# A change to a kernel

A Trainium2 kernel in raw Bass. Each change is traced through the code before it is run; then its result is given, and at the end why.

## The inputs

The reference program's inputs, by name, type and shape:

~~~text
x: float32 [16, 512, 128]
adj: float32 [512, 512]
L0_gnn_W1: float32 [128, 256]
L0_gnn_W2: float32 [256, 512]
L0_gnn_W3: float32 [512, 128]
L0_ffn_Wq_pk: float32 [128, 1024]
L0_ffn_pk_keys: float32 [2, 128, 8, 64]
L0_ffn_Wq: float32 [128, 1024]
L0_ffn_keys_table: float32 [131072, 128]
L0_ffn_values_table: float32 [131072, 128]
L0_ffn_Wo: float32 [1024, 128]
L1_gnn_Wg0: float32 [128, 128]
L1_gnn_bg0: float32 [128]
L1_gnn_Wg1: float32 [128, 128]
L1_gnn_bg1: float32 [128]
L1_gnn_Wih: float32 [4, 512, 128]
L1_gnn_Whh: float32 [4, 512, 128]
L1_gnn_bih: float32 [4, 512]
L1_gnn_bhh: float32 [4, 512]
L1_ffn_W_fx: float32 [128, 512]
L1_ffn_b_fx: float32 [512]
L1_ffn_W_x: float32 [128, 512]
L1_ffn_b_x: float32 [512]
L1_ffn_W_slice: float32 [64, 64]
L1_ffn_b_slice: float32 [64]
L1_ffn_W_q: float32 [64, 64]
L1_ffn_W_k: float32 [64, 64]
L1_ffn_W_v: float32 [64, 64]
L1_ffn_W_out: float32 [512, 128]
L1_ffn_b_out: float32 [128]
L1_ffn_temperature: float32 [1, 8, 1, 1]
~~~

## The kernel

This version passes the check below. Parts that the changes do not touch are left out, as marked.

~~~python
from contextlib import ExitStack
import concourse.bass as bass
from concourse import mybir
F32 = mybir.dt.float32
U32 = mybir.dt.uint32
ALU = mybir.AluOpType
ACT = mybir.ActivationFunctionType
AX = mybir.AxisListType.X
P = 128
B, N, D = 16, 512, 128
T = N // P
H1, H2 = 256, 512
HEADS, DK, NKEYS, TOPK = 8, 64, 128, 16
NKV = NKEYS * NKEYS
SKIPS = 4
SH, SD, G = 8, 64, 64
POS = T * HEADS
UJ = 4
UNITS = TOPK // UJ
SLOTS = 8
# ... lines 21 to 23 left out
ATT_SCALE = float(D) ** -0.5
# ... lines 25 to 27 left out
for _i, _k, _n in ((0, 1, 16), (1, 1, 8), (2, 1, 5), (3, 1, 4), (4, 1, 3), (5, 3, 2), (8, 8, 1)):
    ROWS.append((_i, _k, _n, _at))
    _at += _k * _n
NC = _at
LSTM = [(1, 0, 0, 256), (1, 0, 256, 256)] + [(p, s, 0, N // p) for p in range(2, SKIPS + 1) for s in range(p)]
FRONT_AT = {"stats": 0, "z": 1, "Az": 3, "h1": 5, "Ah0": 8, "Ah1": 10, "h20": 13, "h21": 15, "h22": 17, "h23": 19,
            "P": 22, "y": 75, "z1": 77, "zT": 90}
POST_AT = {"wo": 67, "z": 68, "Uz": 69, "g1": 70, "Ug": 71, "g2": 72, "ht": 96, "z3": 97, "zT": 98, "lg0": 99,
           "lg1": 100, "lg2": 101, "lg3": 102, "Y": 104, "st": 106, "qk": 107, "v": 108, "sim": 109, "aT": 111,
           "vw": 112, "G": 113, "wT0": 114, "wT1": 115, "wT2": 116, "wT3": 117, "o": 119}
LSTM_AT = {74 + 2 * k: k for k in range(len(LSTM))}
# ... lines 39 to 45 stand in the diff
        self.index = {s: k for k, s in enumerate(steps)}
        assert len(self.index) == self.n
    def at(self, b, step):
        return b * self.n + self.index[step] + 1 + self.start
def wait_apart(engine, sem, value, passed):
    engine.wait_ge(sem, value)
    engine.sem_inc(passed, 1)
# ... lines 53 to 63 stand in the diff
POST_ACT = (["sd", "Uz", "g1", "Ug", "g2"] + [(k, u) for u in LSTM for k in ("gates", "tc")] + ["sd3", "zT"]
            + [("ex", t) for t in range(T)] + ["st", "q", "k", "v", "aex", "aT", "vw0", "vw1", "G"]
            + [("wT", t) for t in range(T)])
# ... lines 67 to 73 left out
def build(nc, x, adjT, w1, w2, w3, wqpkT, keysT, wq, table, wo, wg0, wg1, bg0, bg1, wihT, whhT, bih, bhh,
          wfx, bfx, wxT, bx, wsl, bsl, temp, wqs, wks, wvs, wout, bout, c_ident, c_mask, c_iota, c_ones, out):
    with ExitStack() as ctx:
        def sb(name, shape, dt=F32):
            return ctx.enter_context(nc.sbuf_tensor(name, shape, dt))
        def bank(name):
            return ctx.enter_context(nc.psum_tensor(name, [P, 512], F32))
        def sem(name):
            return ctx.enter_context(nc.semaphore(name))
        adj_s = sb("adj_s", [P, T, N])
        adj2_s = sb("adj2_s", [P, T, N])
        w1_s, w2_s, w3_s = sb("w1_s", [P, H1]), sb("w2_s", [P, 2, H2]), sb("w3_s", [P, 4, D])
        keymap = sb("keymap", [P, HEADS, 2, NKEYS])
        wq_s, wo_s = sb("wq_s", [P, HEADS, D]), sb("wo_s", [P, HEADS, D])
        wg0_s, wg1_s = sb("wg0_s", [P, D]), sb("wg1_s", [P, D])
        lw = sb("lw", [P, 2, 2, 4 * D])
        lbias, lbias2 = sb("lbias", [P, SKIPS, 4]), sb("lbias2", [P, SKIPS, 4])
        wfx_s, slmap = sb("wfx_s", [P, SH * SD]), sb("slmap", [P, SH * G])
        wqs_s, wks_s, wvs_s = (sb(n, [SD, SD]) for n in ("wqs_s", "wks_s", "wvs_s"))
# ... lines 93 to 95 left out
        slb_r, bout_r = rows[32:33, 0:512], rows[32:33, 512:512 + D]
        ra_r, bg0_r, bg1_r = rows[64:65, 0:512], rows[64:65, 512:512 + D], rows[64:65, 512 + D:512 + 2 * D]
        temp_s, tinv = sb("temp_s", [P, SH]), sb("tinv", [P, SH])
        ident, mask, iota, ones = sb("ident", [P, P]), sb("mask", [P, P]), sb("iota", [P, NC]), sb("ones", [P, P])
# ... lines 100 to 104 left out
        KT, V = sb("KT", [P, HEADS, N]), sb("V", [P, T, HEADS, D])
# ... lines 106 to 113 left out
        h12, ah = sb("h12", [P, 4, 512]), sb("ah", [P, 2, N])
        up, z = ah[:, 0, :], h12[:, 3, :].rearrange("p (t d) -> p t d", t=T)
        h1_s = h12[:, 0:2, :].rearrange("p a (b c) -> p (a b) c", b=2)
        x1, z1T = sb("x1", [P, T, D]), sb("z1T", [P, N])
        f_st, f_mv, f_sd, f_rs = (sb(n, s) for n, s in
                                  (("f_st", [P, T, 6]), ("f_mv", [P, T, 2]), ("f_sd", [P, T]), ("f_rs", [P, T])))
        KTa, Va = sb("KTa", [P, HEADS, 2 * P]), sb("Va", [P, 2, HEADS, D])
        x1a, z1Ta = sb("x1a", [P, T, D]), sb("z1Ta", [P, N])
# ... lines 122 to 127 stand in the diff
        s_mx, s_sm = sb("s_mx", [P, SH]), sb("s_sm", [P, 2, SH])
        left = qo[:, :, :].rearrange("p h n -> p (h n)")
        z2 = left[:, 0:512].rearrange("p (t d) -> p t d", t=T)
# ... lines 131 to 136 left out
        stT, qs, ks, vs = (left[0:SD, 512 * k:512 * (k + 1)] for k in (2, 3, 6, 7))
# ... lines 138 to 141 left out
        wqpk_u = spare[0:DK, 0:2048].rearrange("p (a f) -> p a f", a=2 * HEADS)
        keys_u = spare[0:DK, 2048:4096].rearrange("p (a k) -> p a k", a=2 * HEADS)
        wx_u = spare[0:SD, 4096:5120].rearrange("p (h f) -> p h f", h=SH)
# ... lines 145 to 151 stand in the diff
        setup_dve = sem("setup_dve")
        gathered = [sem(f"gathered{k}") for k in range(SLOTS)]
        slots_free, diags_made, pairs_out = sem("slots_free"), sem("diags_made"), sem("pairs_out")
        sims = sem("sims")
        wexp, winverted, wnorm = sem("wexp"), sem("winverted"), sem("wnorm")
        fpe, fact, fdve = (Signal(sem(n), s) for n, s in
# ... lines 158 to 182 stand in the diff
        def _(sp):
            def load_x(b, first=False):
                if not first:
                    sp.wait_ge(fdve.sem, fdve.at(b - 1, "x1"))
                sp.dma_start(x_s[:, :, :], x[b].rearrange("(t p) d -> p t d", p=P)).then_inc(x_in, 16)
            def store(b):
                sp.wait_ge(pdve.sem, pdve.at(b, "o"))
                sp.dma_start(out[b].rearrange("(t p) d -> p t d", p=P), x2[:, :, :]).then_inc(stored, 16)
            sp.sem_inc(stored, 16)
            def load_lstm(b):
                for p in range(1, SKIPS + 1):
                    if p > 2:
                        sp.wait_ge(ppe.sem, ppe.at(b, ("gates", LAST_OF[p - 2])))
                    else:
                        sp.wait_ge(ppe.sem, ppe.at(b - 1, ("gates", LAST_OF[p + 2])))
# ... lines 198 to 205 stand in the diff
                load_lstm(b - 1)
                store(b - 1)
            for b in (B - 2, B - 1):
                load_lstm(b)
                store(b)
# ... lines 211 to 218 stand in the diff
                    for u in range(UNITS):
                        slot = (UNITS * r + u) % SLOTS
                        wait_apart(pool, slots_free, m * (2 * HEADS * UNITS) + UNITS * r + u + 1, passed_pool)
# ... lines 222 to 226 left out
                                bounds_check=HEADS * NKV - 1, oob_is_err=False).then_inc(gathered[slot], 16)
        @block.tensor
# ... lines 229 to 235 stand in the diff
                    for p in range(2):
                        last = mm(A[h // 2 % 2][:, cols(2 * (h % 2) + p)], wqpk_u[:, p * HEADS + h, :],
                                  keys_u[:, p * HEADS + h, :], start=True, stop=True)
# ... lines 239 to 256 stand in the diff
                    for m in range(T):
                        last = mm(FA[:, :], z[:, m, :], adj2_s[:, m, :], start=(m == 0), stop=(m == T - 1))
                    last.then_inc(fpe.sem, 1)
                if at == FRONT_AT["h1"]:
                    pe.wait_ge(fact.sem, fact.at(b, "Az"))
                    for half, k in ((FB, "h1a"), (FA, "h1b")):
                        for t in range(2):
                            tt = t + 2 * (k == "h1b")
# ... lines 265 to 286 left out
                    pe.wait_ge(fact.sem, fact.at(b, "P"))
# ... lines 288 to 296 left out
            def similarities(b, t, p, first=False):
                if t >= T:
                    b, t = b + 1, t - T
                pair = b * (POS // 2) + (t * HEADS + p) // 2
                if t == 0 and p == 0:
                    pe.wait_ge(fact.sem, fact.at(b, "zT"))
                if not first:
                    pe.wait_ge(keys.sem, keys.at(pair - 1, "rep"))
                mm(S[:, :], z1T[:, cols(t)], keymap[:, p:p + 2, :, :].rearrange("p a b k -> p (a b k)"),
                   start=True, stop=True).then_inc(sims, 1)
            def weigh(b, p, u, first=False):
                unit = b * (POS * UNITS) + p * UNITS + u
                slot, use = (p * UNITS + u) % SLOTS, b * (POS * UNITS // SLOTS) + (p * UNITS + u) // SLOTS
                if u == 0 and not (first and p < 2):
                    pe.wait_ge(pairs_out, b * POS + p - 1)
                pe.wait_ge(diags_made, unit + 1)
                pe.wait_ge(gathered[slot], (use + 1) * (16 * UJ))
                for j in range(UJ):
                    st, en = (u == 0 and j == 0), (u == UNITS - 1 and j == UJ - 1)
                    mm(KV[p % 2][:, 0:P], ring[:, slot, j, 0:D], diag[:, u % 2, j, :], start=st, stop=en,
                       skip_group_check=True)
# ... lines 318 to 356 stand in the diff
                xs = hT[:, 0:(N // p) * p].rearrange("q (w p) -> q p w", p=p)[:, s, w0:w0 + n]
                if k == 0:
# ... lines 359 to 363 left out
                for gate in range(4):
                    to = A[gate // 2][:, (gate % 2) * 256:(gate % 2) * 256 + n]
                    last = mm(to, lw[:, p % 2, 0, cols(gate)], xs, start=True, stop=(s == 0))
# ... lines 367 to 378 stand in the diff
                    for m in range(T):
                        last = mm(AB[:, :], z2[:, m, :], adj_s[:, m, :], start=(m == 0), stop=(m == T - 1))
# ... lines 381 to 392 left out
                if at == POST_AT["g2"]:
                    pe.wait_ge(pact.sem, pact.at(b, "Ug"))
                    mm(AA[:, :], wg1_s[:, :], u2, start=True, stop=False)
                    mm(AA[:, :], bg1_r, ra_r, start=False, stop=True).then_inc(ppe.sem, 1)
# ... lines 397 to 413 left out
                            pe.wait_ge(pdve.sem, pdve.at(b, ("sb", t - 2)))
# ... lines 415 to 445 left out
                    wait_apart(pe, pdve.sem, pdve.at(b, "at"), passed_pe)
# ... lines 447 to 462 left out
                for t in range(T):
                    if at == POST_AT[f"wT{t}"]:
                        pe.wait_ge(pact.sem, pact.at(b, ("wT", t - 2) if t >= 2 else "G"))
# ... lines 466 to 475 left out
            def step(b, has_front=True, has_post=True, first=False):
                for p in range(POS):
# ... lines 478 to 483 stand in the diff
                            attend(b - 1, p - 1, "v")
                        if u == 2 and p % 2 and (p + 1 < POS - HEADS or has_front):
                            similarities(b, (p + 1) // HEADS + 1, (p + 1) % HEADS)
                        if has_post and u == 2 and p < 2 * HEADS:
# ... lines 488 to 493 stand in the diff
                            post(b - 1, at)
# ... lines 495 to 521 stand in the diff
            def evacuate(dst, src, chain, b, step_in, done, func=ACT.Copy):
                act.wait_ge(chain.sem, chain.at(b, step_in))
                af(dst, src, func).then_inc(done.sem, 1)
            def front(b, at, prologue=False):
                if at == FRONT_AT["z"]:
                    deviation(f_mv, f_sd, fdve.sem, fdve.at(b, "mv"), fact.sem)
                if at == FRONT_AT["Az"]:
                    evacuate(up, FA[:, :], fpe, b, "Az", fact)
                if at == FRONT_AT["h1"]:
                    evacuate(h1_s[:, 0:2, :].rearrange("p a b -> p (a b)"), FB[:, :], fpe, b, "h1a", fact, ACT.Relu)
                    evacuate(h1_s[:, 2:4, :].rearrange("p a b -> p (a b)"), FA[:, :], fpe, b, "h1b", fact, ACT.Relu)
                if at == FRONT_AT["Ah0"]:
                    evacuate(ah[:, 0, :], FB[:, :], fpe, b, "Ah0", fact)
                if at == FRONT_AT["Ah1"]:
                    evacuate(ah[:, 1, :], FA[:, :], fpe, b, "Ah1", fact)
                for c in range(4):
                    if at == FRONT_AT[f"h2{c}"]:
                        evacuate(h12[:, c, :], (FB, FA)[c % 2][:, :], fpe, b, f"h2{c}", fact, ACT.Relu)
                if at == FRONT_AT["P"]:
                    evacuate(up, FB[:, :], fpe, b, "P", fact)
                if at == FRONT_AT["z1"]:
                    deviation(f_mv, f_sd, fdve.sem, fdve.at(b, "mv1"), fact.sem)
                if at == FRONT_AT["zT"]:
                    if not prologue:
                        act.wait_ge(sims, b * (POS // 2))
                        act.wait_ge(x_copied.sem, x_copied.at(b - 1, "X"))
                    evacuate(z1T[:, :], FB[:, :], fpe, b, "zT", fact)
            def copy_kv(b):
                act.wait_ge(pairs_out, (b + 1) * POS)
                act.wait_ge(ppe.sem, ppe.at(b - 1, "o"))
                af(KTa[:, :, :], KT[:, :, 0:2 * P], ACT.Copy)
                af(Va[:, :, :, :].rearrange("p a h d -> p (a h d)"),
                   V[:, 0:2, :, :].rearrange("p a h d -> p (a h d)"), ACT.Copy).then_inc(kv_copied.sem, 1)
            def copy_x(b, first=False):
# ... lines 556 to 560 left out
                af(z1Ta[:, :], z1T[:, :], ACT.Copy).then_inc(x_copied.sem, 1)
            def weights(b, t, h):
                pair = b * (POS // 2) + (t * HEADS + h) // 2
                act.wait_ge(keys.sem, keys.at(pair, "neg"))
                for k in range(2):
                    last = af(wts[:, t % 2, h + k, :], fs[:, k, :], ACT.Exp, bias=neg[:, k, :],
                              accum_out=wsum[:, t % 2, h + k:h + k + 1])
                last.then_inc(wexp, 1)
            def diagonals(b, p, u, first=False):
                t, h = p // HEADS, p % HEADS
                if u == 0:
                    act.wait_ge(wnorm, b * (POS // 2) + p // 2 + 1)
                if not (first and p == 0 and u < 2):
                    act.wait_ge(slots_free, b * (POS * UNITS) + p * UNITS + u - 1 + SLOTS)
                for j in range(UJ):
# ... lines 576 to 598 stand in the diff
                act.wait_ge(ppe.sem, ppe.at(b, ("gates", u)))
                for gate in range(4):
                    last = af(gates[:, gate, 0:n], A[gate // 2][:, (gate % 2) * 256:(gate % 2) * 256 + n],
# ... lines 602 to 604 left out
                af(ctan[:, 0:n], cell[:, 0:n], ACT.Tanh).then_inc(pact.sem, 1)
            def post(b, at):
# ... lines 607 to 622 left out
                for t in range(T):
                    if at == POST_AT[f"lg{t}"]:
                        act.wait_ge(pdve.sem, pdve.at(b, ("sb", t)))
                        af(sw[:, t, :], lg, ACT.Exp).then_inc(pact.sem, 1)
# ... lines 627 to 633 left out
                if at == POST_AT["sim"]:
                    act.wait_ge(pdve.sem, pdve.at(b, "asb"))
                    af(sat, sat, ACT.Exp, scale=SLICE_SCALE).then_inc(pact.sem, 1)
# ... lines 637 to 647 left out
            def step(b, has_front=True, has_post=True, first=False, last=False):
                for p in range(POS):
                    if has_post and 1 <= p <= 2 * HEADS:
                        attend(b - 1, p - 1, "d")
                    for u in range(UNITS):
                        at = p * UNITS + u
                        if at + 1 < POS * UNITS:
# ... lines 655 to 660 stand in the diff
                            attend(b - 1, p - 1, "T")
                        if has_post and u == 1 and 1 <= p <= 2 * HEADS:
                            attend(b - 1, p - 1, "o")
                        if u == 1 and p % 2 and (p < POS - HEADS or has_front):
                            weights(b + 1 if p >= POS - HEADS else b, (p // HEADS + 1) % T, p % HEADS - 1)
                        if has_post and u == 2 and p < 2 * HEADS:
# ... lines 667 to 672 stand in the diff
                            post(b - 1, at)
# ... lines 674 to 692 stand in the diff
        def _(dve):
            tt, ts, tc, red = nc.vector.tensor_tensor, nc.vector.tensor_scalar, nc.vector.tensor_copy, nc.vector.tensor_reduce
            def wide(ap, axis, n):
                ap = ap.unsqueeze(axis)
                shape = list(ap.shape)
                shape[axis] = n
# ... lines 699 to 720 stand in the diff
                    last = nc.vector.bn_stats(st[:, t, :], src[:, t, :])
                last.then_inc(chain.sem, 1)
# ... lines 723 to 726 left out
            def normalise(dst, src, mv, sd, rs, chain, b, names):
                nc.vector.reciprocal(rs[:, :], sd[:, :]).then_inc(chain.sem, 1)
# ... lines 729 to 732 left out
            def front(b, at, first=False):
                if at == FRONT_AT["stats"]:
                    dve.wait_ge(x_in, 16 * (b + 1))
                    statistics(x_s, f_st, f_mv, fdve, b, ("st", "mv"))
                if at == FRONT_AT["z"]:
                    dve.wait_ge(fact.sem, fact.at(b, "sd"))
                    if not first:
                        dve.wait_ge(fpe.sem, fpe.at(b - 1, "zT"))
                    normalise(z, x_s, f_mv, f_sd, f_rs, fdve, b, ("st", "mv", "rs"))
                if at == FRONT_AT["y"]:
                    dve.wait_ge(fpe.sem, fpe.at(b, "y"))
                    if not first:
                        dve.wait_ge(x_copied.sem, x_copied.at(b - 1, "X"))
                    tt(x1[:, :, :], x_s[:, :, :], FA[:, :].rearrange("p (t d) -> p t d", t=T), ALU.add)\
                        .then_inc(fdve.sem, 1)
                    dve.wait_ge(fdve.sem, fdve.at(b, "x1"))
                    statistics(x1, f_st, f_mv, fdve, b, ("st1", "mv1"))
                if at == FRONT_AT["z1"]:
                    dve.wait_ge(fact.sem, fact.at(b, "sd1"))
                    normalise(z, x1, f_mv, f_sd, f_rs, fdve, b, ("st1", "mv1", "rs1"))
# ... lines 753 to 801 left out
            def pairs(b, t, h, first=False):
# ... lines 803 to 833 left out
                ts(neg[:, :, :], fs[:, :, 0:1], -1.0, None, ALU.mult).then_inc(K.sem, 1)
                after("cpos2")
                tc(fpf[:, :, :], fp[:, :, :]).then_inc(K.sem, 1)
            def rows_of(b, t, h, k):
# ... lines 838 to 842 left out
                tt(eq, wide(iota[:, :], 1, TOPK), wide(fpf[:, k, :], 2, NC), ALU.is_equal).then_inc(K.sem, 1)
                after(f"eq{k}")
                tt(eq, eq, wide(ci[:, k, :], 1, TOPK), ALU.mult).then_inc(K.sem, 1)
                after(f"sel{k}")
                with nc.allow_low_precision("one row number below 2^17 and zeros are summed, exact in float32"):
                    red(idx[:, t % 2, h + k, :], eq, AX, ALU.add).then_inc(K.sem, 1)
            def normalise_weights(b, t, h):
                pair = b * (POS // 2) + (t * HEADS + h) // 2
                dve.wait_ge(wexp, pair + 1)
                nc.vector.reciprocal(winv[:, t % 2, h:h + 2], wsum[:, t % 2, h:h + 2]).then_inc(winverted, 1)
                dve.wait_ge(winverted, pair + 1)
                w = wts[:, t % 2, h:h + 2, :]
                tt(w, w, wide(winv[:, t % 2, h:h + 2], 2, TOPK), ALU.mult).then_inc(wnorm, 1)
            def collect(b, p):
                t, h = p // HEADS, p % HEADS
# ... lines 858 to 878 stand in the diff
                gi, gf, gg, go = (gates[:, k, 0:n] for k in range(4))
                dve.wait_ge(pact.sem, pact.at(b, ("gates", u)))
                c, product = cell[:, 0:n], ig[:, 0:n]
                if s:
                    tt(c, c, gf, ALU.mult).then_inc(pdve.sem, 1)
                    tt(product, gi, gg, ALU.mult).then_inc(pdve.sem, 1)
                    dve.wait_ge(pdve.sem, pdve.at(b, ("ig", u)))
                    tt(c, c, product, ALU.add).then_inc(pdve.sem, 1)
                else:
                    tt(c, gi, gg, ALU.mult).then_inc(pdve.sem, 1)
# ... lines 889 to 893 left out
                tt(to, go, ctan[:, 0:n], ALU.mult).then_inc(pdve.sem, 1)
            def post(b, at):
                if at == POST_AT["wo"]:
                    dve.wait_ge(ppe.sem, ppe.at(b, "wo"))
                    dve.wait_ge(stored, 16 * (b + 1))
# ... lines 899 to 922 left out
                        dve.wait_ge(pdve.sem, pdve.at(b, ("mx", t)))
# ... lines 924 to 929 left out
                        dve.wait_ge(pdve.sem, pdve.at(b, ("sm", t)))
# ... lines 931 to 941 left out
                if at == POST_AT["sim"]:
# ... lines 943 to 945 left out
                    nc.vector.reduce_max(s_mx[0:G, :], scores, AX).then_inc(pdve.sem, 1)
                    dve.wait_ge(pdve.sem, pdve.at(b, "amx"))
                    tt(w, scores, wide(s_mx[0:G, :], 2, G), ALU.subtract).then_inc(pdve.sem, 1)
                    dve.wait_ge(pact.sem, pact.at(b, "aex"))
                    red(s_sm[0:G, 0, :], w, AX, ALU.add).then_inc(pdve.sem, 1)
                    dve.wait_ge(pdve.sem, pdve.at(b, "asm"))
                    nc.vector.reciprocal(s_sm[0:G, 1, :], s_sm[0:G, 0, :]).then_inc(pdve.sem, 1)
                    dve.wait_ge(pdve.sem, pdve.at(b, "arc"))
                    tt(w, w, wide(s_sm[0:G, 1, :], 2, G), ALU.mult).then_inc(pdve.sem, 1)
# ... lines 955 to 958 left out
            def step(b, has_front=True, has_post=True, first=False):
                for p in range(POS):
                    for u in range(UNITS):
# ... lines 962 to 967 left out
                        if u == 1 and p % 2 == 0 and (p <= POS - HEADS or has_front) and not (first and p == 0):
                            before = p + HEADS - 2
                            normalise_weights(b + before // POS, before % POS // HEADS, before % HEADS)
                        if u == UNITS - 1:
# ... lines 972 to 994 stand in the diff
    import numpy as np
    import concourse.bacc as bacc
# ... lines 997 to 1000 left out
    arrays = {
# ... lines 1002 to 1013 left out
        "wsl": a["L1_ffn_W_slice"], "bsl": np.tile(a["L1_ffn_b_slice"].reshape(1, G), (1, SH)),
        "temp": np.tile(a["L1_ffn_temperature"].reshape(1, SH), (P, 1)),
# ... lines 1016 to 1018 left out
        "c_iota": np.tile(np.arange(NC, dtype=f), (P, 1)), "c_ones": np.ones((P, P), f),
# ... lines 1020 to 1025 left out
    for name in order:
        v = np.ascontiguousarray(arrays[name])
        feed[f"in_{name}"] = v
        args.append(nc.dram_tensor(f"in_{name}", v.shape, mybir.dt.from_np(v.dtype), kind="ExternalInput").ap())
# ... lines 1030 to 1033 left out
~~~

## The check

Each version is built for the chip and then run in the instruction-level simulator with its race detector on. The run must end, and the outputs must be finite and agree with the reference within bounds. A version can fail by a data race, a semaphore race, a deadlock, NaN or inf, wrong values, a read of memory that it has not written, or a refusal by the build. The simulator fills memory that was never written with NaN and refuses most reads of bytes that still belong to an earlier tile. The race detector takes semaphore waits and drains, with what follows from them, as order. Queue order serves between TensorE's matmuls and transposes, except in the row-tile case below; on another engine it does not order a compute instruction's write after an earlier compute instruction's read, whatever the distance. It also counts as data races, when nothing orders them, two engines on one PSUM bank and 32-partition quadrant, reads included; two matmuls from different row tiles of one tiling mode into one bank and quadrant; and two Pool instructions in which different Q7 cores both read or both write the same 16 partitions, the cores being counted from each operand's start partition. A wait on an engine's compute instruction covers its earlier compute instructions. Most reads of SBUF or PSUM bytes last written under another tensor's name are refused, padding included.

## Change 1, to the kernel above

~~~diff
--- before.py
+++ after.py
@@ -39,7 +39,14 @@
 TOP_AT = {0: "best 8 keys", 2: "next 8 keys", 4: "pairs", 6: "rows 0", 7: "rows 1"}
 COPY_X_AT = 70
 LAST_OF = {u[0]: u for u in LSTM}
-ATT_AT = [(p // 2, 2 * (p % 2), 2 * (p % 2) + 1) for p in range(2 * HEADS)]
+JOBS = 2 * HEADS
+ATT_AT = [(n % HEADS, 2 * (n // HEADS), 2 * (n // HEADS) + 1) for n in range(JOBS)]
+OWN_STEP = {2 * HEADS + 1 + 2 * n: n for n in range(HEADS)}
+LAST_JOBS = [(n, half) for n in range(HEADS - 1) for half in (0, 1)] + [(HEADS - 1, 0)]
+for _n in range(HEADS, JOBS):
+    LAST_JOBS += [(_n, 0), (_n - 1, 1)]
+LAST_JOBS.append((JOBS - 1, 1))
+IN_STEP = 2 * HEADS - 1
 class Signal:
     def __init__(self, sem, steps, start=0):
         self.sem, self.n, self.start = sem, len(steps), start
@@ -53,11 +60,22 @@
 FRONT_PE = ["Az", "h1a", "h1b", "Ah0", "Ah1"] + [f"h2{c}" for c in range(4)] + ["P", "y", "zT"]
 FRONT_ACT = ["sd", "Az", "h1a", "h1b", "Ah0", "Ah1"] + [f"h2{c}" for c in range(4)] + ["P", "sd1", "zT"]
 FRONT_DVE = ["st", "mv", "rs", "z", "x1", "st1", "mv1", "rs1", "z1"]
-ATT_PE, ATT_ACT, ATT_DVE = [], [], []
-for _h, _a, _b in ATT_AT:
-    ATT_PE += [("q", _h)] * (_a == 0) + [(k, _h, i) for k in "sTv" for i in (_a, _b)]
-    ATT_ACT += [("q", _h)] * (_a == 0) + [(k, _h, i) for k in "edTo" for i in (_a, _b)]
-    ATT_DVE += [(k, _h, i) for i in (_a, _b) for k in "mxn"] + [("r", _h, i) for i in (_a, _b)]
+def att_steps(jobs):
+    pe, act, dve = [], [], []
+    for n, half in jobs:
+        h, a, b = ATT_AT[n]
+        two = (a, b)
+        if half == 0:
+            pe += [("q", h)] * (a == 0) + [("s", h, i) for i in two]
+            act += [("q", h)] * (a == 0) + [("e", h, i) for i in two]
+            dve += [(k, h, i) for i in two for k in "mxn"]
+        else:
+            pe += [(k, h, i) for k in "Tv" for i in two]
+            act += [(k, h, i) for k in "dTo" for i in two]
+            dve += [("r", h, i) for i in two]
+    return pe, act, dve
+ATT_PE, ATT_ACT, ATT_DVE = att_steps([(n, half) for n in range(JOBS) for half in (0, 1)])
+LAST_PE, LAST_ACT, LAST_DVE = att_steps(LAST_JOBS)
 POST_PE = (["wo", "Uz", "g1", "Ug", "g2"] + [("gates", u) for u in LSTM] + ["ht", "zT"]
            + [("lg", t) for t in range(T)] + ["Y", "nr", "st", "q", "k", "v", "sim", "aT", "vw", "G"]
            + [("wT", t) for t in range(T)] + ["o"])
@@ -122,6 +140,7 @@
         qo = sb("qo", [P, HEADS, N])
         prob, probT = sb("prob", [P, 2, N]), sb("probT", [P, 2, N])
         a_mx, a_sm, a_dg = sb("a_mx", [P, 2, 2]), sb("a_sm", [P, 2, 2]), sb("a_dg", [P, 2, P])
+        l_mx, l_sm = sb("l_mx", [P, 2, 2]), sb("l_sm", [P, 2, 2])
         x2 = sb("x2", [P, T, D])
         p_st, p_mv, p_sd, p_rs = (sb(n, s) for n, s in
                                   (("p_st", [P, T, 6]), ("p_mv", [P, T, 2]), ("p_sd", [P, T]), ("p_rs", [P, T])))
@@ -145,7 +164,16 @@
         wsl_u, bx_u, bsl_u = spare[0:SD, 5120:5184], spare[0:SD, 5184:5192], spare[32:33, 5248:5760]
         S, KV0, KV1, FA, FB, FC, AA, AB = (bank(f"bank_{n}") for n in "S KV0 KV1 FA FB FC AA AB".split())
         A, KV = (AA, AB), (KV0, KV1)
-        consts_in, x_in, stored = sem("consts_in"), sem("x_in"), sem("stored")
+        REGULAR = (A, prob, probT, a_mx, a_sm, a_dg)
+        SPARE = ((FA, FB), ah, w2_s, l_mx, l_sm, w1_s[:, :].rearrange("p (k n) -> p k n", k=2))
+        def att_work(n, last):
+            return SPARE if last and (n < HEADS or n % 2) else REGULAR
+        def q_of(h, last):
+            if not last:
+                return qo[:, h, :]
+            return adj2_s[:, h, :] if h < T else h12[:, h - T, :]
+        merge_in, front_in, consts_in, x_in = sem("merge_in"), sem("front_in"), sem("consts_in"), sem("x_in")
+        stored = sem("stored")
         passed_dve, passed_pe, passed_pool = sem("passed_dve"), sem("passed_pe"), sem("passed_pool")
         lw_in = [sem("lw_in0"), sem("lw_in1")]
         merged, merged_copied = sem("merged"), sem("merged_copied")
@@ -158,25 +186,26 @@
                            (("front_products", FRONT_PE), ("front_copies", FRONT_ACT), ("front_sums", FRONT_DVE)))
         ape, aact, adve = (Signal(sem(n), s) for n, s in
                            (("att_products", ATT_PE), ("att_copies", ATT_ACT), ("att_sums", ATT_DVE)))
+        ape_l, aact_l, adve_l = Signal(ape.sem, LAST_PE), Signal(aact.sem, LAST_ACT), Signal(adve.sem, LAST_DVE)
         ppe, pact, pdve = (Signal(sem(n), s, start) for n, s, start in
                            (("post_products", POST_PE, len(POST_PE)), ("post_copies", POST_ACT, 0), ("post_sums", POST_DVE, 0)))
         keys = Signal(sem("keys_done"), KEYS_DVE)
         copied = [Signal(sem(f"copied_{n}"), [n]) for n in COPIES]
         kv_copied, x_copied = copied
         block = ctx.enter_context(nc.Block())
-        loads = [(adj_s[:, :, :], adjT.rearrange("(t p) n -> p t n", p=P)), (w1_s[:, :], w1),
-                 (w2_s[:, :, :], w2.rearrange("(c p) n -> p c n", p=P)),
-                 (w3_s[:, :, :], w3.rearrange("(c p) n -> p c n", p=P)),
-                 (wqpk_u, wqpkT), (keys_u, keysT), (wq_s[:, :, :], wq.rearrange("p (h d) -> p h d", h=HEADS)),
+        merge_loads = [(wqpk_u, wqpkT), (keys_u, keysT), (wx_u, wxT), (wsl_u, wsl), (bx_u, bx)]
+        front_loads = [(adj_s[:, :, :], adjT.rearrange("(t p) n -> p t n", p=P)), (w1_s[:, :], w1),
+                       (w2_s[:, :, :], w2.rearrange("(c p) n -> p c n", p=P)),
+                       (w3_s[:, :, :], w3.rearrange("(c p) n -> p c n", p=P)), (ident[:, :], c_ident)]
+        loads = [(temp_s[:, :], temp), (bsl_u, bsl), (iota[:, :], c_iota), (ones[:, :], c_ones),
+                 (lbias[:, :, :], bih), (lbias2[:, :, :], bhh),
+                 (wq_s[:, :, :], wq.rearrange("p (h d) -> p h d", h=HEADS)),
                  (wo_s[:, :, :], wo.rearrange("(h p) d -> p h d", p=P)), (wg0_s[:, :], wg0), (wg1_s[:, :], wg1),
-                 (lbias[:, :, :], bih),
-                 (lbias2[:, :, :], bhh), (wfx_s[:, :], wfx), (wx_u, wxT), (wsl_u, wsl), (bx_u, bx), (bsl_u, bsl),
-                 (temp_s[:, :], temp), (wqs_s[:, :], wqs), (wks_s[:, :], wks), (wvs_s[:, :], wvs),
+                 (wfx_s[:, :], wfx), (wqs_s[:, :], wqs), (wks_s[:, :], wks), (wvs_s[:, :], wvs),
                  (wout_s[:, :, :], wout.rearrange("(h p) d -> p h d", p=SD)), (bfx_r, bfx), (bg0_r, bg0),
-                 (bg1_r, bg1), (bout_r, bout), (ident[:, :], c_ident), (mask[:, :], c_mask), (iota[:, :], c_iota),
-                 (ones[:, :], c_ones)]
-        LOADED = 16 * len(loads)
-        MERGED, SETUP_DVE = HEADS // 2 + 3, 9
+                 (bg1_r, bg1), (bout_r, bout), (mask[:, :], c_mask)]
+        MERGED = HEADS // 2 + 3
+        ADJ2, SLICE_MAP, SETUP_DVE = 2, 7, 9
         def cols(t):
             return slice(t * P, (t + 1) * P)
         @block.sync
@@ -198,8 +227,9 @@
                     sp.dma_start(lw[:, p % 2, 0, :], wihT[:, p - 1, :]).then_inc(lw_in[p % 2], 16)
                     sp.dma_start(lw[:, p % 2, 1, :], whhT[:, p - 1, :]).then_inc(lw_in[p % 2], 16)
             load_x(0, True)
-            for dst, src in loads:
-                sp.dma_start(dst, src).then_inc(consts_in, 16)
+            for group, arrived in ((merge_loads, merge_in), (front_loads, front_in), (loads, consts_in)):
+                for dst, src in group:
+                    sp.dma_start(dst, src).then_inc(arrived, 16)
             load_x(1)
             with nc.sync.Fori(1, B - 1) as b:
                 load_x(b + 1)
@@ -211,8 +241,8 @@
             sp.wait_ge(stored, 16 * (B + 1))
         @block.gpsimd
         def _(pool):
-            pool.wait_ge(merged, MERGED)
-            pool.wait_ge(setup_dve, SETUP_DVE)
+            pool.wait_ge(merged, MERGED - 1)
+            pool.wait_ge(setup_dve, SLICE_MAP)
             with nc.gpsimd.Fori(0, B * T // 2) as m:
                 for r in range(2 * HEADS):
                     wait_apart(pool, keys.sem, keys.at(m * HEADS + r // 2, "row1"), passed_pool)
@@ -229,7 +259,7 @@
         def _(pe):
             mm, tr = nc.tensor.matmul, nc.tensor.transpose
             def setup():
-                pe.wait_ge(consts_in, LOADED)
+                pe.wait_ge(merge_in, 16 * len(merge_loads))
                 for h in range(HEADS):
                     if h % 2 == 0 and h >= 4:
                         pe.wait_ge(merged_copied, h // 2 - 1)
@@ -239,18 +269,20 @@
                     if h % 2:
                         last.then_inc(merged, 1)
                 for h in range(SH):
-                    last = mm(FA[:, h * G:(h + 1) * G], wx_u[:, h, :], wsl_u, start=True, stop=True)
+                    last = mm(KV0[:, h * G:(h + 1) * G], wx_u[:, h, :], wsl_u, start=True, stop=True)
                 last.then_inc(merged, 1)
                 for h in range(SH):
-                    last = mm(FB[32:33, h * G:(h + 1) * G], bx_u[:, h:h + 1], wsl_u, start=True, stop=True)
+                    last = mm(KV1[32:33, h * G:(h + 1) * G], bx_u[:, h:h + 1], wsl_u, start=True, stop=True)
                 last.then_inc(merged, 1)
+                pe.sem_inc(slots_free, SLOTS)
+                pe.sem_inc(ppe.sem, ppe.n)
+                pe.wait_ge(front_in, 16 * len(front_loads))
+                pe.wait_ge(setup_dve, ADJ2)
+            def row_sums():
+                pe.wait_ge(consts_in, 16 * len(loads))
                 for m in range(T):
                     last = mm(FC[64:65, :], ones[:, 0:1], adj_s[:, m, :], start=(m == 0), stop=(m == T - 1))
                 last.then_inc(merged, 1)
-                pe.sem_inc(slots_free, SLOTS)
-                pe.sem_inc(ppe.sem, ppe.n)
-                pe.wait_ge(merged_copied, HEADS // 2)
-                pe.wait_ge(setup_dve, SETUP_DVE)
             def front(b, at):
                 if at == FRONT_AT["Az"]:
                     pe.wait_ge(fdve.sem, fdve.at(b, "z"))
@@ -318,39 +350,47 @@
                     last = mm(KV[p % 2][:, P:2 * P], diag[:, u % 2, j, :], ring[:, slot, j, D:2 * D], start=False,
                               stop=en, skip_group_check=True)
                 last.then_inc(slots_free, 1)
-            def attend(b, p, part):
-                h, ia, ib = ATT_AT[p]
+            def attend(b, job, part, last_batch=False):
+                h, ia, ib = ATT_AT[job]
+                banks, probs, probsT, _, _, dg = att_work(job, last_batch)
+                products, copies = (ape_l, aact_l) if last_batch else (ape, aact)
+                qh = q_of(h, last_batch)
+                if part == "q":
+                    before = job - 2 if last_batch and job > HEADS else job - 1
+                    if before >= 0 and not (last_batch and job == HEADS):
+                        pe.wait_ge(copies.sem, copies.at(b, ("o", ATT_AT[before][0], ATT_AT[before][2])))
+                    if last_batch:
+                        pe.wait_ge(pairs_out, b * POS + ib * HEADS + h + 1)
+                    elif job == 0:
+                        pe.wait_ge(x_copied.sem, x_copied.at(b, "X"))
+                        pe.wait_ge(kv_copied.sem, kv_copied.at(b, "KV"))
+                    if ia == 0:
+                        mm(banks[0][:, :], wq_s[:, h, :], z1T[:, :] if last_batch else z1Ta[:, :], start=True,
+                           stop=True).then_inc(products.sem, 1)
                 for i in (ia, ib):
-                    bk, n = A[i % 2], (i + 1) * P
-                    if part == "q" and i == ia:
-                        if ia == 0:
-                            if h == 0:
-                                pe.wait_ge(x_copied.sem, x_copied.at(b, "X"))
-                                pe.wait_ge(kv_copied.sem, kv_copied.at(b, "KV"))
-                            else:
-                                pe.wait_ge(aact.sem, aact.at(b, ("o", h - 1, 3)))
-                            mm(AA[:, :], wq_s[:, h, :], z1Ta[:, :], start=True, stop=True).then_inc(ape.sem, 1)
-                        else:
-                            pe.wait_ge(aact.sem, aact.at(b, ("o", h, 1)))
+                    bk, n = banks[i % 2], (i + 1) * P
                     if part == "s":
                         if i == 0:
-                            pe.wait_ge(aact.sem, aact.at(b, ("q", h)))
-                        q = qo[:, h, cols(i)]
-                        last = mm(bk[:, 0:min(n, 2 * P)], q, KTa[:, h, 0:min(n, 2 * P)], start=True, stop=True)
-                        if n > 2 * P:
-                            last = mm(bk[:, 2 * P:n], q, KT[:, h, 2 * P:n], start=True, stop=True)
-                        last.then_inc(ape.sem, 1)
+                            pe.wait_ge(copies.sem, copies.at(b, ("q", h)))
+                        q, kept = qh[:, cols(i)], min(n, 2 * P)
+                        if last_batch:
+                            last = mm(bk[:, 0:n], q, KT[:, h, 0:n], start=True, stop=True)
+                        else:
+                            last = mm(bk[:, 0:kept], q, KTa[:, h, 0:kept], start=True, stop=True)
+                            if n > kept:
+                                last = mm(bk[:, kept:n], q, KT[:, h, kept:n], start=True, stop=True)
+                        last.then_inc(products.sem, 1)
                     if part == "T":
-                        pe.wait_ge(aact.sem, aact.at(b, ("d", h, i)))
+                        pe.wait_ge(copies.sem, copies.at(b, ("d", h, i)))
                         for j in range(i + 1):
-                            last = mm(bk[:, cols(j)], prob[:, i % 2, cols(j)], a_dg[:, i % 2, :], start=True, stop=True)
-                        last.then_inc(ape.sem, 1)
+                            last = mm(bk[:, cols(j)], probs[:, i % 2, cols(j)], dg[:, i % 2, :], start=True, stop=True)
+                        last.then_inc(products.sem, 1)
                     if part == "v":
-                        pe.wait_ge(aact.sem, aact.at(b, ("T", h, i)))
+                        pe.wait_ge(copies.sem, copies.at(b, ("T", h, i)))
                         for j in range(i + 1):
-                            v = Va[:, j, h, :] if j < 2 else V[:, j, h, :]
-                            last = mm(bk[:, 0:P], v, probT[:, i % 2, cols(j)], start=(j == 0), stop=(j == i))
-                        last.then_inc(ape.sem, 1)
+                            v = V[:, j, h, :] if last_batch or j >= 2 else Va[:, j, h, :]
+                            last = mm(bk[:, 0:P], v, probsT[:, i % 2, cols(j)], start=(j == 0), stop=(j == i))
+                        last.then_inc(products.sem, 1)
             def lstm(b, k):
                 u = LSTM[k]
                 p, s, w0, n = u
@@ -367,12 +407,13 @@
                     if s:
                         last = mm(to, lw[:, p % 2, 1, cols(gate)], hid[:, 0:n], start=False, stop=True)
                 last.then_inc(ppe.sem, 1)
-            def post(b, at):
+            def post(b, at, last_batch=False):
                 if at == POST_AT["wo"]:
-                    pe.wait_ge(aact.sem, aact.at(b, ("o", HEADS - 1, 3)))
+                    copies = aact_l if last_batch else aact
+                    pe.wait_ge(copies.sem, copies.at(b, ("o", HEADS - 1, T - 1)))
                     for t in range(T):
                         for h in range(HEADS):
-                            last = mm(AA[:, cols(t)], qo[:, h, cols(t)], wo_s[:, h, :], start=(h == 0), stop=(h == HEADS - 1))
+                            last = mm(AA[:, cols(t)], q_of(h, last_batch)[:, cols(t)], wo_s[:, h, :], start=(h == 0), stop=(h == HEADS - 1))
                     last.then_inc(ppe.sem, 1)
                 if at == POST_AT["Uz"]:
                     pe.wait_ge(pdve.sem, pdve.at(b, "z"))
@@ -478,6 +519,10 @@
                     for u in range(UNITS):
                         at = p * UNITS + u
                         weigh(b, p, u, first)
+                        if first and at == 2:
+                            similarities(0, 0, 6)
+                        if first and at == 4:
+                            similarities(0, 1, 0)
                         if has_post and u == 0 and 1 <= p <= 2 * HEADS:
                             attend(b - 1, p - 1, "T")
                         if has_post and u == 1 and 1 <= p <= 2 * HEADS:
@@ -488,6 +533,11 @@
                             attend(b - 1, p, "q")
                         if has_post and u == 3 and p < 2 * HEADS:
                             attend(b - 1, p, "s")
+                        if not has_front:
+                            if u < 2 and p - 1 in OWN_STEP:
+                                attend(b, OWN_STEP[p - 1], "Tv"[u], True)
+                            if u >= 2 and p in OWN_STEP:
+                                attend(b, OWN_STEP[p], "qs"[u - 2], True)
                         if has_front:
                             front(b + 1, at)
                         if has_post:
@@ -495,27 +545,32 @@
             setup()
             for at in range(POS * UNITS):
                 front(0, at)
-            for p in range(0, HEADS, 2):
-                similarities(0, 0, p, first=(p == 0))
-            similarities(0, 1, 0)
+            pe.wait_ge(merged_copied, HEADS // 2)
+            similarities(0, 0, 0, first=True)
+            row_sums()
+            similarities(0, 0, 2)
+            similarities(0, 0, 4)
+            pe.wait_ge(setup_dve, SLICE_MAP)
             step(0, has_post=False, first=True)
+            pe.wait_ge(setup_dve, SETUP_DVE)
             with nc.tensor.Fori(1, B - 1) as b:
                 step(b)
             step(B - 1, has_front=False)
-            for p in range(2 * HEADS):
-                for part in "qsTv":
-                    attend(B - 1, p, part)
+            for n, half in LAST_JOBS[IN_STEP:]:
+                for part in ("qs", "Tv")[half]:
+                    attend(B - 1, n, part, True)
             for at in range(POS * UNITS):
-                post(B - 1, at)
+                post(B - 1, at, True)
         @block.scalar
         def _(act):
             af = nc.scalar.activation
             def setup():
+                act.wait_ge(setup_dve, 1)
+                front(0, FRONT_AT["z"], prologue=True)
                 for k in range(HEADS // 2):
                     act.wait_ge(merged, k + 1)
                     af(keymap[:, 2 * k:2 * k + 2, :, :].rearrange("p a b k -> p (a b k)"), A[k % 2][:, :],
                        ACT.Copy).then_inc(merged_copied, 1)
-                act.wait_ge(setup_dve, 1)
             def deviation(mv, sd, wait_on, value, done):
                 act.wait_ge(wait_on, value)
                 af(sd[:, :], mv[:, :, 1], ACT.Sqrt, bias=eps[:, 0:1]).then_inc(done, 1)
@@ -576,23 +631,26 @@
                     k = u * UJ + j
                     last = af(diag[:, u % 2, j, :], ident[:, :], ACT.Copy, scale=wts[:, t % 2, h, k:k + 1])
                 last.then_inc(diags_made, 1)
-            def attend(b, p, part):
-                h, ia, ib = ATT_AT[p]
+            def attend(b, job, part, last_batch=False):
+                h, ia, ib = ATT_AT[job]
+                banks, probs, probsT, mx, sm, dg = att_work(job, last_batch)
+                products, copies, sums = (ape_l, aact_l, adve_l) if last_batch else (ape, aact, adve)
+                qh = q_of(h, last_batch)
                 if part == "q" and ia == 0:
-                    evacuate(qo[:, h, :], AA[:, :], ape, b, ("q", h), aact)
+                    evacuate(qh, banks[0][:, :], products, b, ("q", h), copies)
                 for i in (ia, ib):
-                    k, bk, n = i % 2, A[i % 2], (i + 1) * P
+                    k, bk, n = i % 2, banks[i % 2], (i + 1) * P
                     if part == "e":
-                        act.wait_ge(adve.sem, adve.at(b, ("n", h, i)))
-                        af(prob[:, k, 0:n], bk[:, 0:n], ACT.Exp, bias=a_mx[:, k, 1:2], scale=ATT_SCALE,
-                           accum_out=a_sm[:, k, 0:1]).then_inc(aact.sem, 1)
+                        act.wait_ge(sums.sem, sums.at(b, ("n", h, i)))
+                        af(probs[:, k, 0:n], bk[:, 0:n], ACT.Exp, bias=mx[:, k, 1:2], scale=ATT_SCALE,
+                           accum_out=sm[:, k, 0:1]).then_inc(copies.sem, 1)
                     if part == "d":
-                        act.wait_ge(adve.sem, adve.at(b, ("r", h, i)))
-                        af(a_dg[:, k, :], ident[:, :], ACT.Copy, scale=a_sm[:, k, 1:2]).then_inc(aact.sem, 1)
+                        act.wait_ge(sums.sem, sums.at(b, ("r", h, i)))
+                        af(dg[:, k, :], ident[:, :], ACT.Copy, scale=sm[:, k, 1:2]).then_inc(copies.sem, 1)
                     if part == "T":
-                        evacuate(probT[:, k, 0:n], bk[:, 0:n], ape, b, ("T", h, i), aact)
+                        evacuate(probsT[:, k, 0:n], bk[:, 0:n], products, b, ("T", h, i), copies)
                     if part == "o":
-                        evacuate(qo[:, h, cols(i)], bk[:, 0:P], ape, b, ("v", h, i), aact)
+                        evacuate(qh[:, cols(i)], bk[:, 0:P], products, b, ("v", h, i), copies)
             def lstm(b, k):
                 u = LSTM[k]
                 p, s, w0, n = u
@@ -655,6 +713,8 @@
                             diagonals(b, (at + 1) // UNITS, (at + 1) % UNITS, first)
                         elif not last:
                             diagonals(b + 1, 0, 0)
+                        if first and 2 <= at <= 4:
+                            weights(0, 0, 2 * (at - 1))
                         if has_post and at == 0:
                             copy_kv(b - 1)
                         if has_post and u == 0 and 1 <= p <= 2 * HEADS:
@@ -667,6 +727,12 @@
                             attend(b - 1, p, "q")
                         if has_post and u == 3 and p < 2 * HEADS:
                             attend(b - 1, p, "e")
+                        if not has_front:
+                            if u < 2 and p - 1 in OWN_STEP:
+                                for part in ("dT", "o")[u]:
+                                    attend(b, OWN_STEP[p - 1], part, True)
+                            if u >= 2 and p in OWN_STEP:
+                                attend(b, OWN_STEP[p], "qe"[u - 2], True)
                         if has_front:
                             front(b + 1, at)
                         if has_post:
@@ -674,19 +740,17 @@
                         if at == COPY_X_AT:
                             copy_x(b, first=first)
             setup()
-            for at in range(POS * UNITS):
+            for at in range(FRONT_AT["z"] + 1, POS * UNITS):
                 front(0, at, prologue=True)
-            for p in range(0, HEADS, 2):
-                weights(0, 0, p)
+            weights(0, 0, 0)
             diagonals(0, 0, 0, first=True)
             step(0, has_post=False, first=True)
             with nc.scalar.Fori(1, B - 1) as b:
                 step(b)
             step(B - 1, has_front=False, last=True)
-            copy_kv(B - 1)
-            for p in range(2 * HEADS):
-                for part in "qedTo":
-                    attend(B - 1, p, part)
+            for n, half in LAST_JOBS[IN_STEP:]:
+                for part in ("qe", "dTo")[half]:
+                    attend(B - 1, n, part, True)
             for at in range(POS * UNITS):
                 post(B - 1, at)
         @block.vector
@@ -699,22 +763,23 @@
                 return ap.to_broadcast(shape)
             def setup():
                 nc.vector.memset(eps[:, :], EPS).then_inc(setup_dve, 1)
-                dve.wait_ge(consts_in, LOADED)
+                for at in (FRONT_AT["stats"], FRONT_AT["z"]):
+                    front(0, at, first=True)
+                dve.wait_ge(front_in, 16 * len(front_loads))
                 tt(adj2_s[:, :, :], adj_s[:, :, :], adj_s[:, :, :], ALU.mult).then_inc(setup_dve, 1)
+                dve.wait_ge(consts_in, 16 * len(loads))
                 ts(tinv[:, :], temp_s[:, :], 0.1, 5.0, ALU.max, ALU.min).then_inc(setup_dve, 1)
                 dve.wait_ge(setup_dve, 3)
                 nc.vector.reciprocal(tinv[:, :], tinv[:, :]).then_inc(setup_dve, 1)
                 dve.wait_ge(setup_dve, 4)
-                dve.wait_ge(merged, HEADS // 2 + 1)
-                tt(slmap[:, :].rearrange("p (h g) -> p h g", h=SH), FA[:, :].rearrange("p (h g) -> p h g", h=SH),
+                dve.wait_ge(merged, MERGED - 2)
+                tt(slmap[:, :].rearrange("p (h g) -> p h g", h=SH), KV0[:, :].rearrange("p (h g) -> p h g", h=SH),
                    wide(tinv[:, :], 2, G), ALU.mult).then_inc(setup_dve, 1)
-                dve.wait_ge(merged, HEADS // 2 + 2)
-                tt(slb_r, FB[32:33, :], bsl_u, ALU.add).then_inc(setup_dve, 1)
+                dve.wait_ge(merged, MERGED - 1)
+                tt(slb_r, KV1[32:33, :], bsl_u, ALU.add).then_inc(setup_dve, 1)
                 dve.wait_ge(setup_dve, 6)
                 b3 = slb_r.rearrange("p (h g) -> p h g", h=SH)
                 tt(b3, b3, wide(tinv[32:33, :], 2, G), ALU.mult).then_inc(setup_dve, 1)
-                dve.wait_ge(merged, MERGED)
-                tc(ra_r, FC[64:65, :]).then_inc(setup_dve, 1)
                 tt(lbias[:, :, :], lbias[:, :, :], lbias2[:, :, :], ALU.add).then_inc(setup_dve, 1)
             def statistics(src, st, mv, chain, b, names):
                 for t in range(T):
@@ -858,21 +923,22 @@
                 dve.wait_ge(slots_free, b * (POS * UNITS) + (p + 1) * UNITS + SLOTS)
                 tc(KT[:, h, cols(t)], KV[p % 2][:, 0:P])
                 tc(V[:, t, h, :], KV[p % 2][:, P:2 * P]).then_inc(pairs_out, 1)
-            def attend(b, p, part):
-                h, ia, ib = ATT_AT[p]
+            def attend(b, job, part, last_batch=False):
+                h, ia, ib = ATT_AT[job]
+                banks, _, _, mx, sm, _ = att_work(job, last_batch)
+                products, copies, sums = (ape_l, aact_l, adve_l) if last_batch else (ape, aact, adve)
                 for i in (ia, ib):
-                    k, n = i % 2, (i + 1) * P
+                    k, bk, n = i % 2, banks[i % 2], (i + 1) * P
                     if part == "m":
-                        dve.wait_ge(ape.sem, ape.at(b, ("s", h, i)))
-                        d = A[k][:, cols(i)]
-                        tt(d, d, mask[:, :], ALU.add).then_inc(adve.sem, 1)
-                        dve.wait_ge(adve.sem, adve.at(b, ("m", h, i)))
-                        nc.vector.reduce_max(a_mx[:, k, 0:1], A[k][:, 0:n], AX).then_inc(adve.sem, 1)
-                        dve.wait_ge(adve.sem, adve.at(b, ("x", h, i)))
-                        ts(a_mx[:, k, 1:2], a_mx[:, k, 0:1], -ATT_SCALE, None, ALU.mult).then_inc(adve.sem, 1)
+                        dve.wait_ge(products.sem, products.at(b, ("s", h, i)))
+                        tt(bk[:, cols(i)], bk[:, cols(i)], mask[:, :], ALU.add).then_inc(sums.sem, 1)
+                        dve.wait_ge(sums.sem, sums.at(b, ("m", h, i)))
+                        nc.vector.reduce_max(mx[:, k, 0:1], bk[:, 0:n], AX).then_inc(sums.sem, 1)
+                        dve.wait_ge(sums.sem, sums.at(b, ("x", h, i)))
+                        ts(mx[:, k, 1:2], mx[:, k, 0:1], -ATT_SCALE, None, ALU.mult).then_inc(sums.sem, 1)
                     if part == "r":
-                        dve.wait_ge(aact.sem, aact.at(b, ("e", h, i)))
-                        nc.vector.reciprocal(a_sm[:, k, 1:2], a_sm[:, k, 0:1]).then_inc(adve.sem, 1)
+                        dve.wait_ge(copies.sem, copies.at(b, ("e", h, i)))
+                        nc.vector.reciprocal(sm[:, k, 1:2], sm[:, k, 0:1]).then_inc(sums.sem, 1)
             def lstm(b, k):
                 u = LSTM[k]
                 p, s, w0, n = u
@@ -972,23 +1038,29 @@
                             collect(b, p)
                             if has_post and p < 2 * HEADS:
                                 attend(b - 1, p, "m")
+                        if not has_front:
+                            if u == 0 and p - 1 in OWN_STEP:
+                                attend(b, OWN_STEP[p - 1], "r", True)
+                            if u == UNITS - 1 and p in OWN_STEP:
+                                attend(b, OWN_STEP[p], "m", True)
                         if has_front:
                             front(b + 1, at)
                         if has_post:
                             post(b - 1, at)
             setup()
-            for at in range(POS * UNITS):
+            for at in range(FRONT_AT["z"] + 1, POS * UNITS):
                 front(0, at, first=True)
             for p in range(0, HEADS, 2):
                 top_keys(0, 0, p, first=(p == 0))
                 normalise_weights(0, 0, p)
+            dve.wait_ge(merged, MERGED)
+            tc(ra_r, FC[64:65, :]).then_inc(setup_dve, 1)
             step(0, has_post=False, first=True)
             with nc.vector.Fori(1, B - 1) as b:
                 step(b)
             step(B - 1, has_front=False)
-            for p in range(2 * HEADS):
-                attend(B - 1, p, "m")
-                attend(B - 1, p, "r")
+            for n, half in LAST_JOBS[IN_STEP:]:
+                attend(B - 1, n, "mr"[half], True)
             for at in range(POS * UNITS):
                 post(B - 1, at)
 def kernel(**a):
~~~

### Trace

1. Hunks in diff order.
   - Tables: `ATT_AT` becomes (n%8, token pair n//8). `OWN_STEP` is {17:0, 19:1, …, 31:7}. `LAST_JOBS` and `IN_STEP`=15 are new.
   - `att_steps` builds the regular and last signal lists.
   - `l_mx`, `l_sm` are new tensors. `SPARE` reuses FA, FB, `ah`, `w2_s`, `w1_s`; last-batch queries live in `adj2_s` and `h12`.
   - The loads split over `merge_in`, `front_in`, `consts_in`.
   - Pool waits for `merged` 6 and `setup_dve` 7.
   - PE setup: slice products move to KV0 and KV1; `row_sums` on FC moves later.
   - `attend` and `post` on PE take a last-batch mode; two similarities move into step 0.
   - ACT: the front's first deviation moves into setup, three `weights` into step 0, and the last `copy_kv` goes.
   - DVE: setup is reordered, `ra_r` comes last, and own jobs are added.

2. Shapes. `w1_s` is [128,256], viewed as [128,2,128], matching `a_dg`. `w2_s` is [128,2,512], matching `probT`, and `ah` is [128,2,512], matching `prob`. `adj2_s` has 4 rows of 512 for heads 0–3, `h12` 4 rows for heads 4–7. All are float32 SBUF. The new tensors add 32 bytes per partition.

3. Do the signal lists match issue order? PE in step: q, s at u=2,3, then T, v at u=0,1 of the next position; the list gives q, s, s, T, T, v, v. ACT gives q, e, e, d, d, T, T, o, o; DVE gives m, x, n per token, then r, r. The first 15 `LAST_JOBS` are both halves of 0–6 and (7,0), and p=31 is the last own position, so (7,1) is left for the tail: (8,0),(7,1),(9,0),(8,1)…(15,0),(14,1),(15,1). All three engines run that slice. Both variants have equal lengths, so `at` agrees, and `attend(b-1)` ends at p=16 before job 0 at p=17. Matches.

4. Setup counts. DVE increments: eps 1, adj2 2, tinv 3, reciprocal 4, slmap 5, slb 6, b3 7, lbias 8, ra_r 9. `MERGED`=7: four keymaps, KV0 is 5, KV1 is 6, row sums 7. `slmap` waits 5, `slb_r` waits 6. Does Pool overwrite staged weights too soon? Its wait of `merged` 6 covers PE reads, and `setup_dve` 7 covers the `bsl_u` load and read. PE waits for 7 before `weigh` writes KV0 or KV1. Each load group is awaited at its full count.

5. FC: may PE overwrite it before DVE has read `FC[64:65, :]`? Before step 0 PE has only waited for 7. `front(1)` starts with `fdve.at(1, "z")`, a DVE instruction of step 0, issued after `tc(ra_r, …)`; a wait covers earlier instructions. In the other direction, `row_sums` follows `similarities(0,0,0)`, which waits for `fact` zT, behind DVE's z1. Closed both ways. `lbias` and `ra_r` are used by posts only from step 1, after PE's wait for 9; ACT reaches them through `ppe` gates.

6. Does the first step deadlock? DVE runs top_keys and normalise for pairs 0–3 before its step.
   - PE issues similarities for pairs 0–2, needing "rep" only up to pair 1.
   - ACT weighs pair 0 and makes diagonal 0, then diagonals 1, 2, 3 at at=0,1,2; diagonal 3 needs `slots_free` 10, that is unit 1 done.
   - PE's units 0–2 need only pair 0's gathers, with eight slots free at first.
   - At at=2 ACT's `weights(0,0,2)` releases DVE's normalise of pair 1, then pair 2's keys, which PE's similarity for pair 3 awaits.
   - Diagonal 4 needs 11 (unit 2, before that similarity); diagonal 5 needs 12 (unit 3, after it).
   - Before diagonal 5, ACT's `weights(0,0,4)` at at=3 needs only pair 2's keys. `weights(0,0,6)` at at=4 needs pair 3's similarity, issued at PE at=2.
   - PE's similarity for pair 4 at at=4 follows pair 3's "rep".
   No cycle. ACT's first deviation needs only `x_in` and eps; keymap copies follow, and DVE's waits on `merged` come after its z.

7. Regular attention reorder. `qo[:, h, :]` is made in job h and read again at tokens 2, 3 in job h+8; output at tokens 0, 1 touches other columns. `KT` at tokens 2, 3 is read by job 8+h by p=9+h, while `collect` overwrites it at p=16+h after `slots_free` from a PE instruction issued later than those reads. Each job's "q" waits for the previous "o" on ib, so bank, `prob` and `a_sm` reuse is ordered.

8. Own jobs in step 15. Keys: job h waits for `pairs_out` b*32+9+h, for tokens 0 and 1 of head h; jobs 8+h wait for b*32+25+h. That covers KT and V. z1T is not rewritten, since the last step has no front. FA and FB were last read at y and zT, before PE's `fact` zT wait. `adj2_s`, `h12`, `ah`, `w1_s`, `w2_s` were read by PE's front; ACT writes them behind waits on later PE products or DVE sums following them.

9. Interleaved tail. Job 9 waits for job 7's "o" and reuses SPARE; job 10 waits for job 8's and reuses REGULAR. `l_mx` is rewritten by m9, which follows s9, hence o7 and e7. `l_sm` is rewritten by e9, after n9 and DVE's r7.

10. Job 8 has no wait on an "o". Does its write of AA collide with DVE's last read of AA in `post(B-2)`, at step 109? `pairs_out` b*32+25 is from at=99 and does not cover it. But PE's T of job 6 at p=30 waits for ACT's "d", which waits for DVE's "r" issued at at=120, after post 119. That wait covers the read. ACT issues that "d" after its own post work as well. Closed.

11. Dropped waits. The last batch no longer waits for `x_copied` or makes `kv_copied`; it reads KT, V, z1T directly. x1a reaches post through `("o", 7, 3)`, the last entry of `LAST_ACT`, issued after `copy_x` at 70. `post` wo reads `q_of` after that same wait.

12. Own-job deadlock: at p+1, u=0, PE weighs, then T waits for d; ACT issues the next diagonal before d; DVE's r needs only ACT's e from u=3. At equal `at`, each engine places own work before the post. No cycle. The post's left-out lines could name FA, FB, `ah` or `h12`; the printed lines show none.

13. Forecast: no fault follows from the printed lines. The riskiest access is job 8's write of AA, closed by DVE's "r" of job 6 at at=120 reaching PE through `("d", 6, i)`. A pass is expected, with left-out post lines as the residual doubt.

Verdict before the run: it passes the check (chance of passing: 82 in 100).

### Result

The version deadlocked.

~~~text
DeadlockException: Deadlock detected!
simulate(): machine quiescent with 21 timeline(s) still parked — deadlock:
  core 0 I-12562: parked on SemWait { wait: SyncWait { sync_type: semaphore, id: 125, ant_name: Some("wexp"), wait_mode: sem_ge_imm, wait_value: Some(2), wait_reg: None }, receive_overhead_ns: 7 }
  core 0 I-1445: parked on SemWait { wait: SyncWait { sync_type: semaphore, id: 137, ant_name: Some("keys_done"), wait_mode: sem_ge_imm, wait_value: Some(43), wait_reg: None }, receive_overhead_ns: 29 }
  core 0 I-19676: parked on SemWait { wait: SyncWait { sync_type: semaphore, id: 130, ant_name: Some("front_sums"), wait_mode: sem_ge_reg, wait_value: None, wait_reg: Some("SP_tmp_93") }, receive_overhead_ns: 0 }
  core 0 I-380: parked on SemWait { wait: SyncWait { sync_type: semaphore, id: 121, ant_name: Some("slots_free"), wait_mode: sem_ge_reg, wait_value: None, wait_reg: Some("Pool_tmp_377") }, receive_overhead_ns: 8 }
  core 0 I-8118: parked on SemWait { wait: SyncWait { sync_type: semaphore, id: 130, ant_name: Some("front_sums"), wait_mode: sem_ge_imm, wait_value: Some(11), wait_reg: None }, receive_overhead_ns: 8 }
[cut]
~~~

## Trying a fix

`front_sums` 11 is `fdve.at(1, "mv")`: 9 + 1 + 1. ACT waits for it in `front(1, 1)` at at=1 of step 0. DVE makes it at at=0 of its own step, but is still before that step, in `normalise_weights(0, 0, 2)`, waiting for `wexp` 2. The change moved that increment to ACT's at=2, so the two wait for each other; trace step 6 left the front out. `keys_done` 43 is likely PE's wait in `similarities(0, 0, 6)` for pair 2; SP and Pool wait downstream, and the message is cut. All three moved `weights` must precede ACT's front at at=1. The same slip is on PE: `similarities(0, 1, 0)` at at=4 follows the Az wait at at=3, while DVE's at=0 likely needs that product. It must precede unit 3, whose diagonal follows ACT's front.

~~~diff
--- before.py
+++ after.py
@@ -522,5 +522,4 @@
                         if first and at == 2:
                             similarities(0, 0, 6)
-                        if first and at == 4:
                             similarities(0, 1, 0)
                         if has_post and u == 0 and 1 <= p <= 2 * HEADS:
@@ -714,6 +713,9 @@
                         elif not last:
                             diagonals(b + 1, 0, 0)
-                        if first and 2 <= at <= 4:
-                            weights(0, 0, 2 * (at - 1))
+                        if first and at == 0:
+                            weights(0, 0, 2)
+                        if first and at == 1:
+                            weights(0, 0, 4)
+                            weights(0, 0, 6)
                         if has_post and at == 0:
                             copy_kv(b - 1)
~~~

ACT makes diagonal 2 before `weights(0, 0, 4)` and `weights(0, 0, 6)`, so PE can finish unit 2 and issue pairs 3 and 4; each waits only for DVE work before its step. DVE then enters step 0 and supplies `mv` to ACT's front. Signal counts, pair order and space stay the same. The risk is a race or deadlock in the last-batch attention, which the early stop hid, or a wait in left-out lines. Chance of passing: 70 in 100.

The patched version passed the check.

The pass confirms that both hunks together end the deadlock; it was not run on a chip. The patch cures the cycle by issue order alone. It gives up part of the stagger: ACT's batch 1 front and unit 3's diagonal now stand behind pair 3's keys. The "must precede unit 3" for `similarities(0, 1, 0)` rests on the guess about DVE's left-out lines at 0; no run tested that hunk alone.

## Why change 1 failed

The order that decides the case is in the code, and the rule is that an engine blocked on a wait issues nothing behind it. A chip's engines also meet only through semaphores, as the Trainium skill's architecture page states, so it would hang too (not run there).

Before the change, ACT's prologue loop `for p in range(0, HEADS, 2)` with `weights(0, 0, p)` gave DVE all four sums before ACT met any wait of batch 1. PE's similarities for pairs 0 to 4 likewise stood before its step 0.

The trace in hindsight. Step 6 went wrong. It closed with "No cycle" after following diagonals, weights and similarities, and took "At at=2 ACT's `weights(0,0,2)` releases DVE's normalise of pair 1" as reachable. It never placed the unchanged `if has_front: front(b + 1, at)` in the order of ACT, nor PE's front at 3 in the path to `similarities(0,1,0)` at 4.

Step 5 had already noted that batch 1's sums are DVE instructions of step 0, but used this only for the FC ordering. Step 12 checked deadlock only for the last batch's own jobs, and step 13's forecast inherited the gap. The patched version's pass bears out its view of job 8's write of AA under this check.

To carry over. When prologue work moves into a software-pipelined step on one engine, list every wait that engine meets before the new position, the unchanged next-batch calls included, and check that an engine whose prologue waits for the moved work does not owe any of them from behind that wait, directly or through another engine.
